# A change to a kernel

A Trainium2 kernel in Tile. Each change is traced through the code before it is run; then its result is given, and at the end why.

## The inputs

From the reference program:

~~~python
kernel_name = 'mk_recurrent_d1_jaxref_r4_863e00'
~~~

The reference program's inputs, by name, type and shape:

~~~text
L0_attn_src: float32 [4, 2048, 256]
L0_attn_Wq: float32 [256, 1024]
L0_attn_bq: float32 [1024]
L0_attn_Wk: float32 [256, 1024]
L0_attn_bk: float32 [1024]
L0_attn_Wv: float32 [256, 1024]
L0_attn_bv: float32 [1024]
L0_attn_Wo: float32 [1024, 256]
L0_attn_bo: float32 [256]
L0_attn_W1: float32 [256, 1024]
L0_attn_b1: float32 [1024]
L0_attn_W2: float32 [1024, 256]
L0_attn_b2: float32 [256]
L0_attn_g1: float32 [256]
L0_attn_be1: float32 [256]
L0_attn_g2: float32 [256]
L0_attn_be2: float32 [256]
L0_ffn_w_gate: float32 [704, 256]
L0_ffn_w_up: float32 [704, 256]
L0_ffn_w_down: float32 [256, 704]
~~~

## The kernel

This version passes the check below. Parts that the changes do not touch are left out, as marked.

~~~python
from contextlib import ExitStack, nullcontext
import concourse.bass as bass
import concourse.tile as tile
from concourse import mybir
from concourse.masks import make_identity
from concourse._compat import with_exitstack
F32 = mybir.dt.float32
BF16 = mybir.dt.bfloat16
U16 = mybir.dt.uint16
AF = mybir.ActivationFunctionType
ALU = mybir.AluOpType
AX = mybir.AxisListType
P = 128
LN_EPS = 1e-5
Z_EPS = 1e-6
BLK = 16
@with_exitstack
def linear_attention_gated_by_fp4_ffn(
    ctx: ExitStack,
    tc: tile.TileContext,
    src: bass.AP,
    Wq: bass.AP,
# ... lines 23 to 41 left out
):
    nc = tc.nc
    B, S, D = src.shape
    HD = Wq.shape[1]
    DH = 64
    FF = W1.shape[1]
    I = w_gate.shape[0]
    ND = D // P
    NH = HD // P
    NF = FF // P
    NI = -(-I // P)
    TAIL = I - (NI - 1) * P
    IH = I // 2
    TB = 2
    T = TB * P
    NB = S // T
    NBLK = B * NB
    HALF = 512
    NSUB = 2 * NB
    const = ctx.enter_context(tc.tile_pool(name="const", bufs=1))
    batch = ctx.enter_context(tc.tile_pool(name="batch", bufs=2))
    work = ctx.enter_context(tc.tile_pool(name="work", bufs=2))
    small = ctx.enter_context(tc.tile_pool(name="small", bufs=4))
    dram = ctx.enter_context(tc.tile_pool(name="dram", bufs=2 * NB, space=bass.MemoryType.DRAM))
    ps = ctx.enter_context(tc.tile_pool(name="ps", bufs=4, space=bass.MemoryType.PSUM))
    pacc = ctx.enter_context(tc.tile_pool(name="pacc", bufs=2, space=bass.MemoryType.PSUM))
    def mm_tile(name):
        return ps.tile([P, 512], F32, tag="mm", name=name)
    def acc_tile(name, tag="acc"):
        return pacc.tile([P, 512], F32, tag=tag, name=name)
    def rows_of(dst, n):
        b, bi = divmod(n, NB)
        return dst[b, bi * T : (bi + 1) * T, :].rearrange("(p j) d -> p j d", j=TB)
    def mm(*args, **kw):
        return tc.keep_in_program_order(nc.tensor.matmul(*args, **kw))
    def tr(*args, **kw):
        return tc.keep_in_program_order(nc.tensor.transpose(*args, **kw))
    in_order = [True]
    class Ordered:
        def __init__(self, engine):
            self.engine = engine
        def __getattr__(self, name):
            op = getattr(self.engine, name)
            def call(*args, **kw):
                ins = op(*args, **kw)
                return tc.keep_in_program_order(ins) if in_order[0] else ins
            return call
    vector, scalar = Ordered(nc.vector), Ordered(nc.scalar)
    x_k = {}
    def load_x(n):
        x_k[n] = work.tile([P, TB, D], F32, tag="x_k", name=f"x_k_{n}")
        nc.sync.dma_start(x_k[n], rows_of(src, n))
    def load_when(dep, t, v, eng=nc.sync):
        if dep is not None:
            first = t[:1, 0, :1] if len(t.shape) == 3 else t[:1, :1]
            nc.gpsimd.tensor_copy(first, dep[:1, :1])
        eng.dma_start(t, v)
    def as_rows(v):
        return v.rearrange("(o f) -> o f", o=1).to_broadcast([P, v.shape[0]])
    load_x(0)
    wk_sb = const.tile([P, ND, HD], F32, name="wk_sb")
    wk_r = Wk.rearrange("(c p) f -> p c f", p=P)
    bk1 = const.tile([P, HD], F32, name="bk1")
    def load_wk(f, eng):
        fs = slice(f * HALF, (f + 1) * HALF)
        eng.dma_start(wk_sb[:, :, fs], wk_r[:, :, fs])
        eng.dma_start(bk1[:, fs], as_rows(bk[fs]))
    load_wk(0, nc.scalar)
    load_x(1)
    load_wk(1, nc.scalar)
    ident = const.tile([P, P], F32, name="ident")
    make_identity(nc, ident)
    warm = mm_tile("warm")
    for _ in range(24):
        tr(warm[:, :P], ident, ident)
    neg_half = const.tile([P, TB], F32, name="neg_half")
    nc.gpsimd.memset(neg_half, -0.5)
    neg_one = const.tile([P, 1], F32, name="neg_one")
    nc.gpsimd.memset(neg_one, -1.0)
    ones = const.tile([P, P], F32, name="ones")
    nc.gpsimd.memset(ones, 1.0)
    wq_sb = const.tile([P, ND, HD], F32, name="wq_sb")
    w1_sb = const.tile([P, ND, FF], F32, name="w1_sb")
    NF2 = NF // 2
    w2_sb = const.tile([P, 7, NF2, P], F32, name="w2_sb")
    W2_OF = {"11": 0, "21": 1, "22": 2, "t1": 3, "t2": 4, "t3": 5, "t4": 6}
    row_tiles = {
        name: const.tile([P, 1, D], F32, name=f"{name}_r")
        for name in ("bo", "g1", "shift", "g2", "be2")
    }
    rows = {name: t.to_broadcast([P, TB, D]) for name, t in row_tiles.items()}
    def by_chunks(w):
        return w.rearrange("(c p) f -> p c f", p=P)
    def load_row(name, v, dep):
        load_when(dep, row_tiles[name][:, 0, :], as_rows(v))
    def w2(q):
        return w2_sb[:, W2_OF[q]]
    def load_w2(dep):
        for q, i, j in (("11", 0, 0), ("t1", 0, 1), ("21", 1, 0), ("22", 1, 1)):
            load_when(
                dep, w2(q), by_chunks(W2)[:, i * NF2 : (i + 1) * NF2, j * P : (j + 1) * P]
            )
    def w2_sums():
        nc.gpsimd.tensor_tensor(w2("t3"), w2("22"), w2("t1"), ALU.subtract)
        nc.gpsimd.tensor_tensor(w2("t1"), w2("t1"), w2("11"), ALU.subtract)
        nc.gpsimd.tensor_tensor(w2("t2"), w2("22"), w2("t1"), ALU.subtract)
        nc.gpsimd.tensor_tensor(w2("t4"), w2("21"), w2("t2"), ALU.subtract)
    later = {
        0: [lambda dep: load_row("bo", bo, dep)],
        2: [lambda dep: load_when(dep, wq_sb, by_chunks(Wq))],
        3: [lambda dep: load_when(dep, w1_sb, by_chunks(W1))],
        4: [
            lambda dep: load_row("g1", g1, dep),
            lambda dep: load_row("shift", be1, dep),
            lambda dep: load_row("g2", g2, dep),
            lambda dep: load_row("be2", be2, dep),
        ],
        5: [lambda dep: load_w2(dep)],
    }
    cols = {}
    def add_b2(dep):
        b2_r = work.tile([P, D], F32, tag="s", name="b2_r", bufs=1)
        load_when(dep, b2_r, as_rows(b2))
        shift = row_tiles["shift"][:, 0, :]
        nc.gpsimd.tensor_tensor(shift, shift, b2_r, ALU.add)
    def small_constants():
        vs = (("bq", bq), ("b1", b1), ("bv", bv), ("g1", g1), ("be1", be1))
        n = sum(v.shape[0] // P for _, v in vs)
        brow = work.tile([n, P], F32, tag="z", name="brow", bufs=1)
        r = 0
        for name, v in vs:
            k = v.shape[0] // P
            nc.sync.dma_start(brow[r : r + k, :], v.rearrange("(c p) -> c p", p=P))
            cols[name] = (r, r + k)
            r += k
        yield
        pb = mm_tile("pb")
        tr(pb[:, :n], brow, ident[:n, :n])
        bcol = const.tile([P, n], F32, name="bcol")
        vector.tensor_copy(bcol, pb[:, :n])
        for name, (lo, hi) in cols.items():
            cols[name] = bcol[:, lo:hi]
        vector.tensor_scalar(cols["bq"], cols["bq"], 1.0, None, ALU.add)
        yield
    low = 1.5 * 2.0**22
    def fp4_scale(x, am, name):
        nb = x.shape[1]
        rs = small.tile([P, I // BLK], F32, tag="rs", name=f"rs_{name}")[:, :nb]
        vector.tensor_reduce(am, x, AX.X, ALU.max, apply_absolute_value=True)
        vector.tensor_scalar(am, am, -1.0 / 6.0, -1e-12, ALU.mult, ALU.min)
        vector.reciprocal(rs, am)
        return rs
    def fp4_grid(x, rs, y, out, name, issue=None):
        fp4_rounded(fp4_scaled(x, rs, y, name, issue), y, out)
    def fp4_scaled(x, rs, y, name, issue=None):
        nb = x.shape[1]
        m = work.tile([P, I // BLK, BLK], BF16, tag="ym", name=f"m_{name}")[:, :nb, :]
        vector.scalar_tensor_tensor(
            y, x, 1.0 - 2.0**-24, rs.unsqueeze(2).to_broadcast([P, nb, BLK]), ALU.mult, ALU.mult
        )
        with tc.issue_after(issue) if issue is not None else nullcontext():
            scalar.activation(m, y, AF.Abs, scale=2.0**22)
        return m
    def fp4_rounded(m, y, out):
        vector.scalar_tensor_tensor(y, m, low, y, ALU.max, ALU.add)
        for dst, lo, hi in out:
            vector.scalar_tensor_tensor(
                dst, m[:, lo:hi, :], low, y[:, lo:hi, :], ALU.max, ALU.subtract
            )
    def blocks(x):
        return x.rearrange("p (k e) -> p k e", e=BLK)
    wgu = const.tile([P, ND, 2 * I], F32, name="wgu")
    wd = const.tile([P, NI, D], F32, name="wd")
    nc.gpsimd.memset(wd[TAIL:, NI - 1, :], 0.0)
    NCH = NI + ND
    XBLK = NI * P // BLK
    grid = const.tile([P, NCH * TB, P], BF16, name="grid")
    scale = const.tile([P, NCH * P // BLK, TB], F32, name="scale")
    nc.gpsimd.memset(scale, 0.0)
    qT = const.tile([P, NCH, T], F32, name="qT")
# ... lines 222 to 224 left out
    def quantize_weight(w, n, name):
        am = small.tile([P, I // BLK], F32, tag="am", name=f"am_{name}")[:, : n // BLK]
        w3 = blocks(w[:, :n])
        rs = fp4_scale(w3, am, name)
        m = fp4_scaled(w3, rs, w3, name)
        yield
        fp4_rounded(m, w3, [(w3, 0, n // BLK)])
        vector.tensor_tensor(
            w3, w3, am.unsqueeze(2).to_broadcast([P, n // BLK, BLK]), ALU.mult
        )
        yield
    def quantize_gu(ks):
        w = work.tile([P, I], F32, tag="h", name=f"wgu_{ks[0]}")
# ... lines 238 to 257 left out
    def load_down():
        w = work.tile([P, ND, I], F32, tag="big", name="w_down")
        nc.sync.dma_start(w, w_down.rearrange("(k p) i -> p k i", p=P))
        return w
    def quantize_down(w, k):
        yield from quantize_weight(w[:, k, :], I, f"wd_{k}")
        for i0 in range(0, NI, 4):
# ... lines 265 to 270 left out
            for lo, hi, rows_ in ((0, n, P),) if i0 + n < NI else ((0, n - 1, P), (n - 1, n, TAIL)):
# ... lines 272 to 274 left out
                )
        yield
    pool = {}
    def stats(x, name, js=range(TB)):
        j0, j1 = js[0], js[-1] + 1
        mv = small.tile([P, TB, 2], F32, tag="mv", name=f"mv_{name}")
        rstd = small.tile([P, TB], F32, tag="rstd", name=f"rstd_{name}")
        for j in js:
            st = small.tile([P, 6], F32, tag="st", name=f"st_{name}_{j}")
            vector.bn_stats(st, x[:, j, :])
            vector.bn_aggr(mv[:, j, :], st)
        vector.tensor_scalar(rstd[:, j0:j1], mv[:, j0:j1, 1], LN_EPS, None, ALU.add)
        pool["last"] = nc.gpsimd.tensor_tensor(
            rstd[:, j0:j1], rstd[:, j0:j1], neg_half[:, j0:j1], ALU.pow
        ).ins
        return mv, rstd
    def normalize(dst, x, mv, rstd):
        for j in range(TB):
            vector.tensor_scalar(
                dst[:, j, :], x[:, j, :], mv[:, j, 0:1], rstd[:, j : j + 1],
                ALU.subtract, ALU.mult,
            )
    def transposes(x, name):
        pt = mm_tile(f"pt_{name}").rearrange("p (c t) -> p c t", c=ND)
        for c in range(ND):
            for j in range(TB):
                tr(
                    pt[:, c, j * P : (j + 1) * P], x[:, j, c * P : (c + 1) * P], ident
                )
        return pt
    xn_d, xnT_d = {}, {}
    keys = {}
    def keys_stats(n):
        if n not in x_k:
            load_x(n)
        return stats(x_k[n], f"0_{n}")
    def keys_norm(n, mv, rstd):
        xn = work.tile([P, TB, D], F32, tag="xn_k", name=f"xn_k_0_{n}", bufs=3)
        normalize(xn, x_k.pop(n), mv, rstd)
        xn_d[n] = dram.tile([P, TB, D], F32, tag="xn_d", name=f"xn_d_{n}")
        nc.sync.dma_start(xn_d[n], xn)
        return xn
    def keys_xnT(n, xn):
        xnT = work.tile([P, ND, T], F32, tag="xnT_k", name=f"xnT_k_0_{n}", bufs=3)
        scalar.copy(xnT, transposes(xn, f"k_{n}"))
        store_xnT(n, xnT)
        return xnT
    def store_xnT(n, xnT):
        xnT_d[n] = dram.tile([P, ND, T], F32, tag="xnT_d", name=f"xnT_d_{n}")
        nc.sync.dma_start(xnT_d[n], xnT)
    def keys_in(b, sub):
        f, bi = divmod(sub, NB)
        n = b * NB + bi
        if f == 0:
            keys[b, sub] = [keys_norm(n, *keys_stats(n))]
        else:
            xn = work.tile([P, TB, D], F32, tag="xn_k", name=f"xn_k_1_{n}", bufs=3)
            xnT = work.tile([P, ND, T], F32, tag="xnT_k", name=f"xnT_k_1_{n}", bufs=3)
            keys[b, sub] = [xn, xnT]
            nc.sync.dma_start(xn, xn_d[n])
            nc.sync.dma_start(xnT, xnT_d[n])
    def keys_apart(b, sub, issue=None):
        f, bi = divmod(sub, NB)
        if f > 0:
            return
        n = b * NB + bi
        half = keys[b, sub][0].bitcast(U16).rearrange("p j (c f h) -> p h c j f", c=ND, h=2)
        apart = work.tile([P, 2, ND, TB, P], U16, tag="e", name=f"apart_{n}", bufs=3)
        with tc.issue_after(issue) if issue is not None else nullcontext():
            for h in range(2):
                scalar.copy(apart[:, h], half[:, h])
        apartT = work.tile([P, 2, ND * T], U16, tag="kk", name=f"apartT_{n}", bufs=3)
        nc.sync.dma_start(
            apartT.rearrange("p h (m t) -> p (h m) t", t=P),
            apart.rearrange("p h c j f -> p (h c j f)"),
            transpose=True,
        )
        keys[b, sub].append(apartT)
    def keys_T(b, sub, issue=None):
        f, bi = divmod(sub, NB)
        if f > 0:
            return
        n = b * NB + bi
        xn, *apartT = keys[b, sub]
        xnT = work.tile([P, ND, T], F32, tag="xnT_k", name=f"xnT_k_0_{n}", bufs=3)
        if apartT:
            with tc.issue_after(issue):
                scalar.copy(
                    xnT.bitcast(U16).rearrange("p c (t h) -> p h (c t)", h=2), apartT[0]
                )
        else:
            scalar.copy(xnT, transposes(xn, f"k_{n}"))
        store_xnT(n, xnT)
        keys[b, sub] = [xn, xnT]
    def key_sums(b, f, tag):
        keys[b, "acc", f] = batch.tile([P, HALF], F32, tag="kacc", name=f"kacc_{b}_{f}")
        keys[b, "pxk", f] = [acc_tile(f"pxk_{b}_{f}_{d}", tag) for d in range(ND)]
    def key_product(xnT, f, j, nm):
        fs = slice(f * HALF, (f + 1) * HALF)
        pk = mm_tile(f"pk_{nm}_{j}")
        for c in range(ND):
            mm(
                pk, xnT[:, c, j * P : (j + 1) * P], wk_sb[:, c, fs],
                start=c == 0, stop=c == ND - 1,
            )
        k1 = work.tile([P, HALF], F32, tag="q1", name=f"k1_{nm}_{j}", bufs=3)
        with tc.issue_after(keys["kh"]) if "kh" in keys else nullcontext():
            vector.tensor_tensor(k1, pk, bk1[:, fs], ALU.add)
        e = work.tile([P, HALF], F32, tag="e", name=f"ek_{nm}_{j}", bufs=3)
        keys["exp"] = scalar.activation(e, k1, AF.Exp, bias=neg_one).ins
        return k1, e
    def key_elu(b, f, k1, e, nm, first):
        kacc = keys[b, "acc", f]
        kk = work.tile([P, HALF], F32, tag="kk", name=f"kk_{nm}", bufs=3)
        ins = vector.scalar_tensor_tensor(kk, e, 1.0, k1, ALU.min, ALU.max)
        if first:
            acc = nc.gpsimd.tensor_copy(kacc, kk)
        else:
            acc = nc.gpsimd.tensor_tensor(kacc, kacc, kk, ALU.add)
        pool["last"] = acc.ins
        return kk, ins.ins
    def key_xk(b, f, xn, j, kk, first, last):
        for d in range(ND):
            mm(keys[b, "pxk", f][d], xn[:, j, d * P : (d + 1) * P], kk, start=first, stop=last)
    def keys_k(b, sub):
        f, bi = divmod(sub, NB)
        xn, xnT = keys[b, sub]
        if bi == 0:
            key_sums(b, f, "pxk")
        kks = []
        for j in range(TB):
            nm = f"{b}_{sub}"
            kk, ins = key_elu(
                b, f, *key_product(xnT, f, j, nm), f"{nm}_{j}", bi == 0 and j == 0
            )
            kks.append(kk)
        keys[b, sub].append(kks)
        return ins
    def keys_xk(b, sub):
        f, bi = divmod(sub, NB)
        xn, _, kks = keys.pop((b, sub))
        for j in range(TB):
            key_xk(b, f, xn, j, kks[j], bi == 0 and j == 0, bi == NB - 1 and j == TB - 1)
    kh, m_sb = {}, {}
    def m_of_half(b, f, dep=None, ahead=False):
        nm = f"{b}_{f}"
        fs = slice(f * HALF, (f + 1) * HALF)
        wv = batch.tile([P, ND, HALF], F32, tag="wv", name=f"wv_{nm}", bufs=1)
        load_when(dep, wv, by_chunks(Wv)[:, :, fs])
        wo = batch.tile([P, 4, D], F32, tag="wo", name=f"wo_{nm}", bufs=1)
        load_when(dep, wo, by_chunks(Wo)[:, 4 * f : 4 * f + 4, :])
        if ahead:
            yield
        if f == 0:
            kh[b] = batch.tile([P, NH, 32], F32, tag="kh", name=f"kh_{b}")
            nc.gpsimd.memset(kh[b], 0.0)
        m = m_sb[b, f] = batch.tile([P, 4, D], F32, tag="m", name=f"m_{nm}", bufs=3)
        kacc = keys.pop((b, "acc", f))
        pxk = keys.pop((b, "pxk", f))
        xk = batch.tile([P, ND, HALF], F32, tag="xk", name=f"xk_{nm}", bufs=1)
        for d in range(ND):
            scalar.copy(xk[:, d, :], pxk[d])
        pks = mm_tile(f"pks_{nm}")
        mm(pks[:1, :], ones[:, 0:1], kacc, start=True, stop=True)
        krow = work.tile([P, HALF], F32, tag="x1T", name=f"krow_{nm}", bufs=1)[:1, :]
        scalar.copy(krow, pks[:1, :])
        k_d = dram.tile([1, HALF], F32, tag="k_d", name=f"k_d_{nm}", bufs=2)
        nc.sync.dma_start(k_d, krow)
        yield
        ksum = work.tile([P, 4, P], F32, tag="x1", name=f"ksum_{nm}")
        nc.sync.dma_start(
            ksum, k_d.rearrange("o (c f) -> o c f", c=4).to_broadcast([P, 4, P])
        )
        own = work.tile([P, 4, P], F32, tag="kk", name=f"own_{nm}", bufs=3)
        kcol = small.tile([P, 4], F32, tag="kcol", name=f"kcol_{nm}")
        vector.tensor_tensor(own, ksum, ident.unsqueeze(1).to_broadcast([P, 4, P]), ALU.mult)
        vector.tensor_reduce(kcol, own, AX.X, ALU.add)
        for i in range(2):
            hs = slice(i * DH, (i + 1) * DH)
            r0 = 2 * f + i
            ins = vector.tensor_copy(kh[b][hs, 4 * f : 4 * f + 4, r0], kcol[hs, :])
            if f > 0:
                keys["kh"] = ins.ins
        yield
        pkv = mm_tile(f"pkv_{nm}")[:, : 4 * DH].rearrange("p (c f) -> p c f", c=4)
        kv = work.tile([P, 4, P], F32, tag="s", name=f"kv_{nm}", bufs=1)
        nc.gpsimd.memset(kv, 0.0)
        for ci in range(4):
            for d in range(ND):
                for h in range(2):
                    cs = slice(ci * P + h * DH, ci * P + (h + 1) * DH)
                    mm(
                        pkv[h * DH : (h + 1) * DH, ci, :], wv[:, d, cs], xk[:, d, cs],
                        start=d == 0, stop=d == ND - 1,
                    )
        for ci in range(4):
            for h in range(2):
                hs = slice(h * DH, (h + 1) * DH)
                c = 4 * f + ci
                vector.scalar_tensor_tensor(
                    kv[hs, ci, hs], ksum[hs, ci, hs], cols["bv"][hs, c : c + 1],
                    pkv[hs, ci, :], ALU.mult, ALU.add,
                )
        yield
        for c2 in range(2):
            pm = mm_tile(f"pm_{nm}_{c2}").rearrange("p (c d) -> p c d", c=2)
            for ci in range(2):
                mm(
                    pm[:, ci, :], kv[:, 2 * c2 + ci, :], wo[:, 2 * c2 + ci, :],
                    start=True, stop=True,
                )
            scalar.copy(m[:, 2 * c2 : 2 * c2 + 2, :], pm)
        yield
    blk = {n: {} for n in range(NBLK)}
    def load_xn(n):
        blk[n]["xn"] = work.tile([P, TB, D], F32, tag="xn", name=f"xn_{n}", bufs=2)
        nc.sync.dma_start(blk[n]["xn"], xn_d[n])
    def attention_addend(n, behind=True):
        xn = blk[n]["xn"]
        with tc.issue_after(pool["last"]) if behind else nullcontext():
            pool["last"] = nc.gpsimd.tensor_tensor(xn, xn, rows["bo"], ALU.add).ins
    def load_xnT(n):
        blk[n]["xnT"] = work.tile([P, ND, T], F32, tag="xnT", name=f"xnT_{n}", bufs=1)
        nc.sync.dma_start(blk[n]["xnT"], xnT_d[n])
    def scales_x(n):
        x3 = blocks(blk[n]["xn"].rearrange("p j d -> p (j d)"))
        blk[n]["rs_x"] = fp4_scale(x3, scale[:, XBLK:, :].rearrange("p k j -> p j k"), f"x_{n}")
    def grid_of_x(n, issue=None):
        xn = blk[n]["xn"]
        y = work.tile([P, TB * D // BLK, BLK], F32, tag="y", name=f"y_{n}", bufs=1)
        per_j = D // BLK
# ... lines 506 to 515 left out
    def scales_h(n, j):
        blk[n]["rs_h", j] = fp4_scale(blocks(blk[n]["h"][j]), scale[:, : I // BLK, j], f"h_{n}_{j}")
    def grid_of_h(n, j, issue=None):
        h3 = blocks(blk[n]["h"][j])
        fp4_grid(
            h3, blk[n].pop(("rs_h", j)), h3, [(blocks(grid_h[:, j, :I]), 0, I // BLK)],
            f"h_{n}_{j}", issue,
        )
    gridT = {}
    def chunks_of(h, x):
        return slice(0 if h else NI, NCH if x else NI)
    def spread_scales(n, h, x):
# ... lines 528 to 531 left out
        sT = work.tile([P, P], F32, tag="scaleT", name=f"scaleT_{n}", bufs=1)
        scalar.copy(sT, ptT)
        s_d = dram.tile([P, P], F32, tag="scale_d", name=f"scale_d_{n}", bufs=2)
# ... lines 535 to 541 left out
    def grid_T(n, lo, hi):
        if n not in gridT:
            gridT[n] = work.tile([P, NCH * TB, P], BF16, tag="gridT", name=f"gridT_{n}", bufs=1)
        nc.sync.dma_start(
            gridT[n][:, lo:hi, :], grid[:, lo:hi, :].rearrange("p m f -> p (m f)"), transpose=True
        )
    def quantized_x(n):
        qx = qT[:, NI:, :]
        t = gridT[n][:, NI * TB :, :].rearrange("p (c j) t -> p c (j t)", j=TB)
        return vector.tensor_tensor(qx, qx, t, ALU.mult)
    def quantized_h(n, j):
        qh = qT[:, :NI, j * P : (j + 1) * P]
        return vector.tensor_tensor(qh, qh, gridT[n][:, j * NI : (j + 1) * NI, :], ALU.mult)
    def gate_up(n):
        blk[n]["h"] = []
        for j in range(TB):
            h = work.tile([P, I], F32, tag="h", name=f"h_{n}_{j}")
            blk[n]["h"].append(h)
            for i in range(2):
                halves = []
                for part in range(2):
                    pg = mm_tile(f"pg_{n}_{j}_{i}_{part}")[:, :IH]
                    lo = part * I + i * IH
                    for c in range(ND):
                        mm(
                            pg, qT[:, NI + c, j * P : (j + 1) * P], wgu[:, c, lo : lo + IH],
                            start=c == 0, stop=c == ND - 1,
                        )
                    halves.append(pg)
                    if part == 0:
                        yield
                hh = h[:, i * IH : (i + 1) * IH]
                scalar.activation(hh, halves[0], AF.Silu)
                ins = vector.tensor_tensor(hh, hh, halves[1], ALU.mult)
                if (j, i) == (1, 0):
                    blk[n]["late"] = ins.ins
                yield
    def down(n, j):
        if j == 0:
            blk[n]["pd"] = acc_tile(f"pd_{n}").rearrange("p (j d) -> p j d", j=TB)
        pd = blk[n]["pd"]
        for i in range(NI):
            mm(
                pd[:, j, :], qT[:, i, j * P : (j + 1) * P], wd[:, i, :], start=i == 0, stop=i == NI - 1
            )
        if j < TB - 1:
            return
        g = work.tile([P, TB, D], F32, tag="g", name=f"g_{n}")
        scalar.activation(g, pd, AF.Silu)
        o = work.tile([P, TB, D], F32, tag="o", name=f"o_{n}")
        x = work.tile([P, TB, D], F32, tag="x", name=f"x_{n}", bufs=1)
        nc.sync.dma_start(x, rows_of(src, n))
        blk[n]["g"], blk[n]["o"], blk[n]["x"] = g, o, x
    def gate_addend(n):
        g, o, x = (blk[n][k] for k in ("g", "o", "x"))
        with tc.issue_after(pool["last"]):
            nc.gpsimd.tensor_tensor(o, g, rows["be2"], ALU.mult)
            nc.gpsimd.tensor_tensor(o, o, x, ALU.add)
            pool["last"] = nc.gpsimd.tensor_tensor(g, g, rows["g2"], ALU.mult).ins
    def ffn_addend(n, behind=True):
        x1 = blk[n]["x1"]
        with tc.issue_after(pool["last"]) if behind else nullcontext():
            nc.gpsimd.tensor_tensor(x1, x1, rows["g1"], ALU.mult)
            pool["last"] = nc.gpsimd.tensor_tensor(x1, x1, rows["shift"], ALU.add).ins
    def q_of(n, first=None):
        xnT = blk[n].pop("xnT")
        zq = work.tile([P, NH, T], F32, tag="big", name=f"zq_{n}")
        blk[n]["zq"] = zq
        behind = None
        for cc in range(0, NH, 2):
            pq = mm_tile(f"pq_{n}_{cc}").rearrange("p (c t) -> p c t", c=2)
            q1 = work.tile([P, 2, T], F32, tag="q1", name=f"q1_{n}_{cc}", bufs=3)
            e = work.tile([P, 2, T], F32, tag="e", name=f"e_{n}_{cc}", bufs=3)
            for ci in range(2):
                c = cc + ci
                for d in range(ND):
                    mm(
                        pq[:, ci, :], wq_sb[:, d, c * P : (c + 1) * P], xnT[:, d, :],
                        start=d == 0, stop=d == ND - 1,
                    )
            for ci in range(2):
                c = cc + ci
                scalar.activation(
                    q1[:, ci, :], pq[:, ci, :], AF.Identity, bias=cols["bq"][:, c : c + 1]
                )
            scalar.activation(e, q1, AF.Exp, bias=neg_one)
            if first is not None and cc == 0:
                behind = first()
            with tc.issue_after(behind.ins) if behind is not None else nullcontext():
                vector.scalar_tensor_tensor(zq[:, cc : cc + 2, :], e, 1.0, q1, ALU.min, ALU.max)
    def sums(n, issue=None):
        zq = blk[n]["zq"]
        khb = kh[n // NB]
        pz = mm_tile(f"pz_{n}")[:, :T]
        for c in range(NH):
            qs = slice(32 * (c % 4), 32 * (c % 4) + 32)
            mm(pz[qs], khb[:, c, :], zq[:, c, :], start=c < 4, stop=c >= 4)
        z = work.tile([P, T], F32, tag="z", name=f"z_{n}", bufs=1)
        with tc.issue_after(issue) if issue is not None else nullcontext():
            vector.tensor_scalar(z, pz, Z_EPS, None, ALU.add)
        ins = vector.reciprocal(z, z)
        z_d = dram.tile([P, T], F32, tag="z_d", name=f"z_d_{n}", bufs=2)
        nc.sync.dma_start(z_d, z)
        zb = blk[n]["zb"] = work.tile([P, NH, T], F32, tag="zb", name=f"zb_{n}", bufs=1)
        by_row = z_d.rearrange("(q r) t -> r q t", q=4)
        for g in range(2):
            for i in range(2):
                nc.sync.dma_start(
                    zb[i * DH : (i + 1) * DH, 4 * g : 4 * g + 4, :],
                    by_row[2 * g + i : 2 * g + i + 1].to_broadcast([DH, 4, T]),
                )
        return ins
    def qz(n):
        zq, zb = blk[n]["zq"], blk[n].pop("zb")
        for g in range(2):
            cs = slice(4 * g, 4 * g + 4)
            ins = vector.tensor_tensor(zq[:, cs, :], zq[:, cs, :], zb[:, cs, :], ALU.mult)
        return ins.ins
    def attention(n):
        zq = blk[n].pop("zq")
        m = [m_sb[n // NB, f] for f in range(2)]
        pa = acc_tile(f"pa_{n}").rearrange("p (j d) -> p j d", j=TB)
        for j in range(TB):
            for c in range(NH):
                mm(
                    pa[:, j, :], zq[:, c, j * P : (j + 1) * P], m[c // 4][:, c % 4, :],
                    start=c == 0, stop=c == NH - 1,
                )
        x1 = work.tile([P, TB, D], F32, tag="x1", name=f"x1_{n}")
        vector.tensor_tensor(x1, blk[n].pop("xn"), pa, ALU.add)
        mv, rstd = stats(x1, f"1_{n}")
        normalize(x1, x1, mv, rstd)
        blk[n]["x1"] = x1
    def x1_T(n):
        x1 = blk[n]["x1"]
        pt = transposes(x1, f"x1_{n}")
        x1T = work.tile([P, ND, T], F32, tag="x1T", name=f"x1T_{n}", bufs=1)
        for c in range(ND):
            ins = scalar.activation(
                x1T[:, c, :], pt[:, c, :], AF.Identity,
                bias=cols["be1"][:, c : c + 1], scale=cols["g1"][:, c : c + 1],
            )
        blk[n]["x1T"] = x1T
        blk[n]["act"] = ins.ins
    def ffn_1(n, chunks=range(NF)):
        x1T = blk[n]["x1T"]
        if "hT" not in blk[n]:
            blk[n]["hT"] = work.tile([P, NF, T], F32, tag="big", name=f"hT_{n}")
        hT = blk[n]["hT"]
        for cc in chunks[::2]:
# ... lines 692 to 705 left out
    def ffn_sums(n):
# ... lines 707 to 711 left out
        t = work.tile([P, 4, NF2, P], F32, tag="zb", name=f"hs_{n}", bufs=1)
# ... lines 713 to 721 left out
    PY_SLOT = {2: (0, 0), 3: (0, 1), 4: (0, 2), 1: (0, 3), 6: (1, 0), 7: (1, 1), 5: (1, 2)}
    def ffn_2(n, to, order=(1, 2, 4, 3, 5, 7, 6)):
        py = blk[n].setdefault("py", {})
        done = blk[n].get("done", 0)
        blk[n]["done"] = to
        for at in range(done, to):
# ... lines 728 to 734 left out
            else:
# ... lines 736 to 739 left out
                }[i]
            mm(
                py[bank][:, slot, :], h[:, c, :], w2(w)[:, c, :], start=c == 0, stop=c == NF2 - 1
            )
    def output(n):
        g, o, x1, py = (blk[n][k] for k in ("g", "o", "x1", "py"))
        s = work.tile([P, TB, D], F32, tag="s", name=f"s_{n}", bufs=1)
        def quarters(t):
            return t.rearrange("p j (h d) -> p (j h) d", h=2)
        def of(bank, slot, n):
            return py[bank][:, slot : slot + 1, :].to_broadcast([P, n, P])
        s4, x4 = quarters(s), quarters(x1)
        vector.tensor_tensor(s4, x4, py[0], ALU.add)
        vector.tensor_tensor(s4[:, :3, :], s4[:, :3, :], of(0, 3, 3), ALU.add)
        vector.tensor_tensor(s4[:, 1:, :], s4[:, 1:, :], of(1, 0, 3), ALU.add)
        vector.tensor_tensor(s4[:, 2:, :], s4[:, 2:, :], of(1, 1, 2), ALU.add)
        vector.tensor_tensor(s4[:, 1::2, :], s4[:, 1::2, :], of(1, 2, 2), ALU.add)
        mv, rstd = stats(s, f"2_{n}")
        for j in range(TB):
            vector.scalar_tensor_tensor(
                s[:, j, :], s[:, j, :], mv[:, j, 0:1], g[:, j, :], ALU.subtract, ALU.mult
            )
        for j in range(TB):
            vector.scalar_tensor_tensor(
                o[:, j, :], s[:, j, :], rstd[:, j : j + 1], o[:, j, :], ALU.mult, ALU.add
            )
        nc.sync.dma_start(rows_of(out, n), o)
    def step(gen, times=1):
        for _ in range(times):
            next(gen, None)
    gate = gate_up(0)
    constants = small_constants()
    xn = keys_norm(0, *keys_stats(0))
    for f in range(2):
        fs = slice(f * HALF, (f + 1) * HALF)
        nc.gpsimd.tensor_scalar(bk1[:, fs], bk1[:, fs], 1.0, None, ALU.add)
        key_sums(0, f, ("pxk", "acc")[f])
    xnT = keys_xnT(0, xn)
    ready = weight = iter(())
    for n in range(NB):
        more = n + 1 < NB
        tiles = [(f, j) for f in range(2) for j in range(TB)]
        k, kk = {}, {}
        def product(i):
            k[i] = key_product(xnT, *tiles[i], f"0_{n}_{tiles[i][0]}")
        def elu(i):
            f, j = tiles[i]
            kk[i], _ = key_elu(0, f, *k[i], f"0_{n}_{f}_{j}", n == 0 and j == 0)
        def onto_xn(i):
            f, j = tiles[i]
            key_xk(0, f, xn, j, kk[i], n == 0 and j == 0, not more and j == TB - 1)
        product(0)
        if more:
            st = keys_stats(n + 1)
        product(1)
        elu(0)
        product(2)
        dep = kk[0]
        elu(1)
        if more:
            xn_next = keys_norm(n + 1, *st)
        elu(2)
        onto_xn(0)
        product(3)
        if 2 * n < 2 * I // P:
            weight = quantize_gu(range(2 * n, min(2 * n + 2, 2 * I // P)))
        step(weight)
        for load in later.get(n, ()):
            load(dep)
        onto_xn(1)
        step(ready)
# ... lines 811 to 813 left out
        elu(3)
        if not more:
            quantized_x(-1)
        if more:
            xnT = keys_xnT(n + 1, xn_next)
        step(weight)
        onto_xn(3)
# ... lines 821 to 848 left out
    for sub in range(2):
# ... lines 850 to 855 left out
    last = NBLK - 1
    def keys_beside(n):
        return n // NB + 1 < B
    def block_addends(n):
        if n > 0 and keys_beside(n - 1):
            ffn_addend(n - 1)
        if n == 0:
            attention_addend(0)
            attention_addend(1)
        elif keys_beside(n - 1):
            attention_addend(n + 1)
    for n in range(NBLK):
        b, bi = divmod(n, NB)
# ... lines 869 to 906 left out
            def values():
                quantized_h(n, 0)
                return quantized_x(n)
# ... lines 910 to 942 left out
        for sub in next_subs if n > 0 else ():
# ... lines 944 to 953 left out
        for sub in next_subs if n == 0 else ():
            keys_in(bn + 1, sub)
        for sub in next_subs[:1]:
# ... lines 957 to 962 left out
        for sub in next_subs[1:]:
# ... lines 964 to 988 left out
        for sub in next_subs[:1]:
# ... lines 990 to 994 left out
_INS = [
# ... lines 996 to 1001 left out
_OUTS = [((4, 2048, 256), "float32")]
def kernel(**inputs):
# ... lines 1004 to 1010 left out
    for name in _INS:
        a = _np.ascontiguousarray(inputs[name])
        arrays[f"in_{name}_dram"] = a
        args.append(nc.dram_tensor(f"in_{name}_dram", a.shape, _mybir.dt.from_np(a.dtype), kind="ExternalInput").ap())
    for i, (shape, dtype) in enumerate(_OUTS):
        dt = _mybir.dt.from_np(_np.dtype(dtype))
        args.append(nc.dram_tensor(f"out_{i}_dram", shape, dt, kind="ExternalOutput").ap())
# ... lines 1018 to 1023 left out
~~~

## The check

Each version is built for the chip and then run in the instruction-level simulator with its race detector on. The run must end, and the outputs must be finite and agree with the reference within bounds. A version can fail by a data race, a semaphore race, a deadlock, NaN or inf, wrong values, a read of memory that it has not written, or a refusal by the build. The simulator fills memory that was never written with NaN and refuses most reads of bytes that still belong to an earlier tile. Tile gives a tile its slot at its first write; tiles of one tag take their slots in the order in which the code first writes them, while other ready work may be reordered; a deadlock over slots is found when the kernel is built.

## Change 1, to the kernel above

~~~diff
--- before.py
+++ after.py
@@ -101,14 +101,29 @@
     load_x(0)
     wk_sb = const.tile([P, ND, HD], F32, name="wk_sb")
     wk_r = Wk.rearrange("(c p) f -> p c f", p=P)
-    bk1 = const.tile([P, HD], F32, name="bk1")
+    row0 = {"k": work.tile([P, 2, HD], F32, tag="big", name="row0_k")}
     def load_wk(f, eng):
         fs = slice(f * HALF, (f + 1) * HALF)
         eng.dma_start(wk_sb[:, :, fs], wk_r[:, :, fs])
-        eng.dma_start(bk1[:, fs], as_rows(bk[fs]))
+        eng.dma_start(row0["k"][:, 0, fs], as_rows(Wk[0, fs]))
     load_wk(0, nc.scalar)
+    nc.scalar.dma_start(row0["k"][:1, 1, :], bk.rearrange("(o f) -> o f", o=1))
     load_x(1)
     load_wk(1, nc.scalar)
+    def load_row0(name, W, v, dep):
+        t = row0[name] = work.tile(
+            [P, 2, HD], F32, name=f"row0_{name}", **dict(q=dict(tag="big"), v=dict(tag="zb", bufs=1))[name]
+        )
+        load_when(dep, t[:, 0, :], as_rows(W[0, :]))
+        load_when(dep, t[:1, 1, :], v.rearrange("(o f) -> o f", o=1))
+    def bias_in_row0(name, w, f, eng):
+        fs = slice(f * HALF, (f + 1) * HALF)
+        for c in (1, 0):
+            eng.tensor_tensor(w[:, c, :], w[:, c, :], row0[name][:, 0, fs], ALU.subtract)
+        scalar.activation(
+            w[:1, 0, :], row0[name][:1, 1, fs], AF.Identity,
+            bias=(nought if name == "v" else ones)[:1, 0:1],
+        )
     ident = const.tile([P, P], F32, name="ident")
     make_identity(nc, ident)
     warm = mm_tile("warm")
@@ -118,8 +133,10 @@
     nc.gpsimd.memset(neg_half, -0.5)
     neg_one = const.tile([P, 1], F32, name="neg_one")
     nc.gpsimd.memset(neg_one, -1.0)
-    ones = const.tile([P, P], F32, name="ones")
+    ones = const.tile([P, TB], F32, name="ones")
     nc.gpsimd.memset(ones, 1.0)
+    nought = const.tile([P, 1], F32, name="nought")
+    nc.gpsimd.memset(nought, 0.0)
     wq_sb = const.tile([P, ND, HD], F32, name="wq_sb")
     w1_sb = const.tile([P, ND, FF], F32, name="w1_sb")
     NF2 = NF // 2
@@ -148,16 +165,37 @@
         nc.gpsimd.tensor_tensor(w2("t4"), w2("21"), w2("t2"), ALU.subtract)
     later = {
         0: [lambda dep: load_row("bo", bo, dep)],
-        2: [lambda dep: load_when(dep, wq_sb, by_chunks(Wq))],
-        3: [lambda dep: load_when(dep, w1_sb, by_chunks(W1))],
+        1: [lambda dep: load_row0("q", Wq, bq, dep)],
+        2: [
+            lambda dep: load_when(dep, wq_sb, by_chunks(Wq)),
+            lambda dep: load_row0("v", Wv, bv, dep),
+        ],
+        3: [
+            lambda dep: load_when(dep, w1_sb, by_chunks(W1)),
+            lambda dep: load_wv(1, dep),
+            lambda dep: wq_bias(0),
+        ],
         4: [
+            lambda dep: wq_bias(1),
+            lambda dep: wv_bias(1),
+            lambda dep: load_wv(0, dep),
             lambda dep: load_row("g1", g1, dep),
             lambda dep: load_row("shift", be1, dep),
             lambda dep: load_row("g2", g2, dep),
             lambda dep: load_row("be2", be2, dep),
         ],
-        5: [lambda dep: load_w2(dep)],
+        5: [lambda dep: wv_bias(0), lambda dep: load_w2(dep)],
     }
+    def wq_bias(f):
+        bias_in_row0("q", wq_sb[:, :, f * HALF : (f + 1) * HALF], f, nc.gpsimd)
+    wv_sb, wv_d = {}, {}
+    def load_wv(f, dep):
+        wv_sb[f] = batch.tile([P, ND, HALF], F32, tag="wv", name=f"wv_{f}", bufs=1)
+        load_when(dep, wv_sb[f], by_chunks(Wv)[:, :, f * HALF : (f + 1) * HALF])
+    def wv_bias(f):
+        bias_in_row0("v", wv_sb[f], f, nc.gpsimd)
+        wv_d[f] = dram.tile([P, ND, HALF], F32, tag=f"wv_d{f}", name=f"wv_d{f}", bufs=1)
+        nc.sync.dma_start(wv_d[f], wv_sb[f])
     cols = {}
     def add_b2(dep):
         b2_r = work.tile([P, D], F32, tag="s", name="b2_r", bufs=1)
@@ -165,7 +203,7 @@
         shift = row_tiles["shift"][:, 0, :]
         nc.gpsimd.tensor_tensor(shift, shift, b2_r, ALU.add)
     def small_constants():
-        vs = (("bq", bq), ("b1", b1), ("bv", bv), ("g1", g1), ("be1", be1))
+        vs = (("b1", b1), ("g1", g1), ("be1", be1))
         n = sum(v.shape[0] // P for _, v in vs)
         brow = work.tile([n, P], F32, tag="z", name="brow", bufs=1)
         r = 0
@@ -181,7 +219,6 @@
         vector.tensor_copy(bcol, pb[:, :n])
         for name, (lo, hi) in cols.items():
             cols[name] = bcol[:, lo:hi]
-        vector.tensor_scalar(cols["bq"], cols["bq"], 1.0, None, ALU.add)
         yield
     low = 1.5 * 2.0**22
     def fp4_scale(x, am, name):
@@ -308,13 +345,20 @@
         if n not in x_k:
             load_x(n)
         return stats(x_k[n], f"0_{n}")
+    def ones_in(xn, eng=None):
+        if eng is None:
+            scalar.copy(xn[:, :, 0], ones)
+        else:
+            eng.memset(xn[:, :, 0], 1.0)
     def keys_norm(n, mv, rstd):
         xn = work.tile([P, TB, D], F32, tag="xn_k", name=f"xn_k_0_{n}", bufs=3)
-        normalize(xn, x_k.pop(n), mv, rstd)
+        normalize(xn, x_k[n], mv, rstd)
         xn_d[n] = dram.tile([P, TB, D], F32, tag="xn_d", name=f"xn_d_{n}")
         nc.sync.dma_start(xn_d[n], xn)
         return xn
-    def keys_xnT(n, xn):
+    def keys_xnT(n, xn, apart=False):
+        if not apart:
+            ones_in(xn)
         xnT = work.tile([P, ND, T], F32, tag="xnT_k", name=f"xnT_k_0_{n}", bufs=3)
         scalar.copy(xnT, transposes(xn, f"k_{n}"))
         store_xnT(n, xnT)
@@ -335,6 +379,8 @@
             nc.sync.dma_start(xnT, xnT_d[n])
     def keys_apart(b, sub, issue=None):
         f, bi = divmod(sub, NB)
+        with tc.issue_after(issue) if issue is not None else nullcontext():
+            ones_in(keys[b, sub][0])
         if f > 0:
             return
         n = b * NB + bi
@@ -363,35 +409,25 @@
                     xnT.bitcast(U16).rearrange("p c (t h) -> p h (c t)", h=2), apartT[0]
                 )
         else:
+            ones_in(xn)
             scalar.copy(xnT, transposes(xn, f"k_{n}"))
         store_xnT(n, xnT)
         keys[b, sub] = [xn, xnT]
     def key_sums(b, f, tag):
-        keys[b, "acc", f] = batch.tile([P, HALF], F32, tag="kacc", name=f"kacc_{b}_{f}")
         keys[b, "pxk", f] = [acc_tile(f"pxk_{b}_{f}_{d}", tag) for d in range(ND)]
     def key_product(xnT, f, j, nm):
-        fs = slice(f * HALF, (f + 1) * HALF)
         pk = mm_tile(f"pk_{nm}_{j}")
-        for c in range(ND):
+        for c in (1, 0):
             mm(
-                pk, xnT[:, c, j * P : (j + 1) * P], wk_sb[:, c, fs],
-                start=c == 0, stop=c == ND - 1,
-            )
-        k1 = work.tile([P, HALF], F32, tag="q1", name=f"k1_{nm}_{j}", bufs=3)
-        with tc.issue_after(keys["kh"]) if "kh" in keys else nullcontext():
-            vector.tensor_tensor(k1, pk, bk1[:, fs], ALU.add)
+                pk, xnT[:, c, j * P : (j + 1) * P], wk_sb[:, c, f * HALF : (f + 1) * HALF],
+                start=c == 1, stop=c == 0,
+            )
         e = work.tile([P, HALF], F32, tag="e", name=f"ek_{nm}_{j}", bufs=3)
-        keys["exp"] = scalar.activation(e, k1, AF.Exp, bias=neg_one).ins
-        return k1, e
-    def key_elu(b, f, k1, e, nm, first):
-        kacc = keys[b, "acc", f]
+        keys["exp"] = scalar.activation(e, pk, AF.Exp, bias=neg_one).ins
+        return pk, e
+    def key_elu(k1, e, nm):
         kk = work.tile([P, HALF], F32, tag="kk", name=f"kk_{nm}", bufs=3)
         ins = vector.scalar_tensor_tensor(kk, e, 1.0, k1, ALU.min, ALU.max)
-        if first:
-            acc = nc.gpsimd.tensor_copy(kacc, kk)
-        else:
-            acc = nc.gpsimd.tensor_tensor(kacc, kacc, kk, ALU.add)
-        pool["last"] = acc.ins
         return kk, ins.ins
     def key_xk(b, f, xn, j, kk, first, last):
         for d in range(ND):
@@ -404,9 +440,7 @@
         kks = []
         for j in range(TB):
             nm = f"{b}_{sub}"
-            kk, ins = key_elu(
-                b, f, *key_product(xnT, f, j, nm), f"{nm}_{j}", bi == 0 and j == 0
-            )
+            kk, ins = key_elu(*key_product(xnT, f, j, nm), f"{nm}_{j}")
             kks.append(kk)
         keys[b, sub].append(kks)
         return ins
@@ -418,9 +452,11 @@
     kh, m_sb = {}, {}
     def m_of_half(b, f, dep=None, ahead=False):
         nm = f"{b}_{f}"
-        fs = slice(f * HALF, (f + 1) * HALF)
-        wv = batch.tile([P, ND, HALF], F32, tag="wv", name=f"wv_{nm}", bufs=1)
-        load_when(dep, wv, by_chunks(Wv)[:, :, fs])
+        if wv_sb.get(f) is not None:
+            wv = wv_sb.pop(f)
+        else:
+            wv = batch.tile([P, ND, HALF], F32, tag="wv", name=f"wv_{nm}", bufs=1)
+            nc.sync.dma_start(wv, wv_d[f])
         wo = batch.tile([P, 4, D], F32, tag="wo", name=f"wo_{nm}", bufs=1)
         load_when(dep, wo, by_chunks(Wo)[:, 4 * f : 4 * f + 4, :])
         if ahead:
@@ -429,32 +465,20 @@
             kh[b] = batch.tile([P, NH, 32], F32, tag="kh", name=f"kh_{b}")
             nc.gpsimd.memset(kh[b], 0.0)
         m = m_sb[b, f] = batch.tile([P, 4, D], F32, tag="m", name=f"m_{nm}", bufs=3)
-        kacc = keys.pop((b, "acc", f))
         pxk = keys.pop((b, "pxk", f))
         xk = batch.tile([P, ND, HALF], F32, tag="xk", name=f"xk_{nm}", bufs=1)
         for d in range(ND):
             scalar.copy(xk[:, d, :], pxk[d])
+        yield
         pks = mm_tile(f"pks_{nm}")
-        mm(pks[:1, :], ones[:, 0:1], kacc, start=True, stop=True)
-        krow = work.tile([P, HALF], F32, tag="x1T", name=f"krow_{nm}", bufs=1)[:1, :]
-        scalar.copy(krow, pks[:1, :])
-        k_d = dram.tile([1, HALF], F32, tag="k_d", name=f"k_d_{nm}", bufs=2)
-        nc.sync.dma_start(k_d, krow)
-        yield
-        ksum = work.tile([P, 4, P], F32, tag="x1", name=f"ksum_{nm}")
-        nc.sync.dma_start(
-            ksum, k_d.rearrange("o (c f) -> o c f", c=4).to_broadcast([P, 4, P])
-        )
-        own = work.tile([P, 4, P], F32, tag="kk", name=f"own_{nm}", bufs=3)
-        kcol = small.tile([P, 4], F32, tag="kcol", name=f"kcol_{nm}")
-        vector.tensor_tensor(own, ksum, ident.unsqueeze(1).to_broadcast([P, 4, P]), ALU.mult)
-        vector.tensor_reduce(kcol, own, AX.X, ALU.add)
+        for ci in range(4):
+            mm(
+                pks[:, ci : ci + 1], xk[:1, 0, ci * P : (ci + 1) * P], ones[:1, :1],
+                start=True, stop=True,
+            )
         for i in range(2):
             hs = slice(i * DH, (i + 1) * DH)
-            r0 = 2 * f + i
-            ins = vector.tensor_copy(kh[b][hs, 4 * f : 4 * f + 4, r0], kcol[hs, :])
-            if f > 0:
-                keys["kh"] = ins.ins
+            vector.tensor_copy(kh[b][hs, 4 * f : 4 * f + 4, 2 * f + i], pks[hs, :4])
         yield
         pkv = mm_tile(f"pkv_{nm}")[:, : 4 * DH].rearrange("p (c f) -> p c f", c=4)
         kv = work.tile([P, 4, P], F32, tag="s", name=f"kv_{nm}", bufs=1)
@@ -467,14 +491,9 @@
                         pkv[h * DH : (h + 1) * DH, ci, :], wv[:, d, cs], xk[:, d, cs],
                         start=d == 0, stop=d == ND - 1,
                     )
-        for ci in range(4):
-            for h in range(2):
-                hs = slice(h * DH, (h + 1) * DH)
-                c = 4 * f + ci
-                vector.scalar_tensor_tensor(
-                    kv[hs, ci, hs], ksum[hs, ci, hs], cols["bv"][hs, c : c + 1],
-                    pkv[hs, ci, :], ALU.mult, ALU.add,
-                )
+        for h in range(2):
+            hs = slice(h * DH, (h + 1) * DH)
+            scalar.copy(kv[hs, :, hs], pkv[hs])
         yield
         for c2 in range(2):
             pm = mm_tile(f"pm_{nm}_{c2}").rearrange("p (c d) -> p c d", c=2)
@@ -610,7 +629,6 @@
         behind = None
         for cc in range(0, NH, 2):
             pq = mm_tile(f"pq_{n}_{cc}").rearrange("p (c t) -> p c t", c=2)
-            q1 = work.tile([P, 2, T], F32, tag="q1", name=f"q1_{n}_{cc}", bufs=3)
             e = work.tile([P, 2, T], F32, tag="e", name=f"e_{n}_{cc}", bufs=3)
             for ci in range(2):
                 c = cc + ci
@@ -619,16 +637,11 @@
                         pq[:, ci, :], wq_sb[:, d, c * P : (c + 1) * P], xnT[:, d, :],
                         start=d == 0, stop=d == ND - 1,
                     )
-            for ci in range(2):
-                c = cc + ci
-                scalar.activation(
-                    q1[:, ci, :], pq[:, ci, :], AF.Identity, bias=cols["bq"][:, c : c + 1]
-                )
-            scalar.activation(e, q1, AF.Exp, bias=neg_one)
+            scalar.activation(e, pq, AF.Exp, bias=neg_one)
             if first is not None and cc == 0:
                 behind = first()
             with tc.issue_after(behind.ins) if behind is not None else nullcontext():
-                vector.scalar_tensor_tensor(zq[:, cc : cc + 2, :], e, 1.0, q1, ALU.min, ALU.max)
+                vector.scalar_tensor_tensor(zq[:, cc : cc + 2, :], e, 1.0, pq, ALU.min, ALU.max)
     def sums(n, issue=None):
         zq = blk[n]["zq"]
         khb = kh[n // NB]
@@ -769,12 +782,16 @@
             next(gen, None)
     gate = gate_up(0)
     constants = small_constants()
-    xn = keys_norm(0, *keys_stats(0))
+    st = keys_stats(0)
+    xn = work.tile([P, TB, D], F32, tag="xn_k", name="xn_first", bufs=3)
+    normalize(xn, x_k[0], *st)
+    ones_in(xn, vector)
+    bias_in_row0("k", wk_sb[:, :, :HALF], 0, vector)
+    keys_norm(0, *st)
+    bias_in_row0("k", wk_sb[:, :, HALF:], 1, nc.gpsimd)
     for f in range(2):
-        fs = slice(f * HALF, (f + 1) * HALF)
-        nc.gpsimd.tensor_scalar(bk1[:, fs], bk1[:, fs], 1.0, None, ALU.add)
         key_sums(0, f, ("pxk", "acc")[f])
-    xnT = keys_xnT(0, xn)
+    xnT = keys_xnT(0, xn, True)
     ready = weight = iter(())
     for n in range(NB):
         more = n + 1 < NB
@@ -784,7 +801,7 @@
             k[i] = key_product(xnT, *tiles[i], f"0_{n}_{tiles[i][0]}")
         def elu(i):
             f, j = tiles[i]
-            kk[i], _ = key_elu(0, f, *k[i], f"0_{n}_{f}_{j}", n == 0 and j == 0)
+            kk[i], _ = key_elu(*k[i], f"0_{n}_{f}_{j}")
         def onto_xn(i):
             f, j = tiles[i]
             key_xk(0, f, xn, j, kk[i], n == 0 and j == 0, not more and j == TB - 1)
~~~

### Trace

1. The diff, hunk by hunk.
   - `bk1` goes. `row0["k"]` takes a `big` slot, and `load_row0` and `bias_in_row0` are added.
   - `ones` shrinks to [P, TB]; `nought` is added.
   - `later` gains row-0 loads, `wq_bias`, `load_wv` and `wv_bias`. `wv_sb` holds tiles of tag `wv` (bufs=1), and `wv_d` holds DRAM copies.
   - `bq` and `bv` leave `small_constants`.
   - `ones_in` writes column 0 of `xn`. `keys_norm` no longer pops `x_k`. `keys_xnT`, `keys_apart` and `keys_T` call `ones_in`.
   - `kacc`, `k1` and `keys["kh"]` go. `Exp` and the elu read PSUM `pk`.
   - `m_of_half` takes `wv` from `wv_sb` or `wv_d`, and gets key sums from row 0 of `xk`.
   - `q_of` drops `q1` and reads `pq`.
   - The prologue normalizes `xn_first` and applies the k bias.

2. Algebra. A normalized row sums to zero, so feature 0 equals minus the sum of the others. Subtracting row 0 from every row of W removes feature 0's contribution, and the freed row (partition 0, chunk 0) carries bias times 1. In `bias_in_row0` the loop `for c in (1, 0)` subtracts, then the ScalarE activation overwrites `w[:1, 0, :]` with the bias, plus 1 for q and k, plus 0 for v. That agrees with the removed `+1.0` on `bk1` and `bq`.

3. Does the residual lose feature 0? `keys_norm` writes `xn` and starts `nc.sync.dma_start(xn_d[n], xn)` before any `ones_in`. Tile orders the later one-column write behind that read, so `xn_d` stays raw. For n=0 a separate `xn_first` carries the ones, while `keys_norm(0, *st)` stores a clean copy. `xnT_d` carries ones, which is what `q_of` with the biased `wq_sb` needs. Closed by those lines.

4. Does keeping `x_k[n]` cause a wrong reuse? `keys_stats` loads only if n is absent, and with f == 0 each n occurs once. `x_k[0]` is read twice, both times before `x_k_2` is loaded. No stale handle is read there.

5. Sub-blocks with f = 1 read raw `xn_d`. `ones_in` stands in `keys_apart` before `if f > 0: return`. Whether every f = 1 sub calls `keys_apart` is in left-out lines, so this stays open and carries no weight.

6. Operands. `scalar.activation(e, pk, ...)` reads PSUM, which is legal. `scalar_tensor_tensor(kk, e, 1.0, pk, ...)` has one PSUM tensor input; the Trainium skill's PSUM page allows a VectorE instruction at most one. The same holds for `zq` with `pq`. The GpSimd subtractions touch `wk_sb`, `wq_sb`, `wv_sb` and `row0`, all SBUF. The `pks` product has K=1, M=128, N=1 into columns 0 to 3 of one bank; each is a complete one-matmul group, so clearing bits over the bank harms no pending sum. These are legal.

7. Slots of `big` and `zb`. HD = 1024, so `row0` is 2*1024*4 = 8192 bytes; `zq` is 8*256*4 = 8192 as well, and `zb` equal. `row0_k` is done in the prologue. `row0_q` lives from n=1 to `wq_bias(1)` at n=4. `row0_v` holds `zb` from n=2 to `wv_bias(0)` at n=5, before any printed `sums`. Nothing circular shows. SBUF shrinks through `bk1`, `kacc` and `q1`.

8. PSUM lifetime. `pk` now lives until `elu`. In the first phase `product(0)`, `product(1)`, `elu(0)`, `product(2)` leaves at most two or three open tiles of `mm`, with four slots, and `elu` needs no further `mm` tile. It closes on the printed order.

9. Tag `wv`, one slot, by trip.
   - n=3: `load_wv(1, dep)` sets `wv_sb[1]` to tile wv_1, which takes the slot at `load_when`'s GpSimd copy.
   - n=4: `wv_bias(1)` edits wv_1 and stores it to `wv_d[1]`. Then `load_wv(0, dep)` makes wv_0, whose first write needs wv_1's release.
   - n=5: `wv_bias(0)` edits wv_0 and stores it to `wv_d[0]`.
   
   Is wv_1 finished once stored? Its release depends on all of its accessors, so later uses of the handle count.

10. Who uses the handle? `m_of_half(0, 0)` runs `if wv_sb.get(f) is not None: wv = wv_sb.pop(f)` and gets wv_0, as intended. `m_of_half(0, 1)` asks `wv_sb.get(1)`. Neither `wv_bias` nor `load_wv(0, ...)` removes entry 1; the only removal in the changed code is this `pop`. The name `wv_sb` is introduced by the diff, so unchanged left-out lines cannot clear it. The test is true and `wv` becomes wv_1, not a fresh tile loaded from `wv_d[1]`. The `pkv` matmuls of half 1 then read `wv[:, d, cs]` from wv_1. Half 1 of batch 0 has to run, since `attention` reads `m_sb[n // NB, f]` for both f.

11. Consequence. wv_1 cannot be released until the `pkv_0_1` matmuls finish, yet wv_0 needs that same slot at n=4. Can the half-1 matmuls come first? They need `xk_0_1`, and `xk` has bufs=1. Half 0 gets there first: `xk_0_0` holds the slot until `pkv_0_0` has read it. `pkv_0_0` multiplies by wv_0. The cycle is: wv_0's first write waits for wv_1's release; the release waits for `pkv_0_1`; that waits for `xk_0_1`; that waits for `xk_0_0`'s release; that waits for `pkv_0_0`; that waits for wv_0.

12. Could reordering escape? `mm` keeps matmuls in program order, which also puts `pkv_0_0` before `pkv_0_1`. First writes of one tag follow code order, so wv_0 must follow wv_1 and `xk_0_1` must follow `xk_0_0`. The ScalarE activation in `wv_bias(0)` adds another blocker wherever `in_order` holds. No schedule breaks the loop.

13. Later batches: both entries are popped by then, so `m_of_half(1, f)` would take fresh tiles from `wv_d`; the fault belongs to batch 0 alone. If the slot had been handed over anyway, half 1 would read another tile's bytes, but release accounting prevents that handover.

14. Weighing. The algebra, operands, other slots and PSUM tiles close; the `keys_apart` calls stay unseen. The stale `wv_sb[1]` handle creates a slot cycle that is certain on every schedule and is met when the slots are assigned, before any value exists. The forecast is a deadlock over the `wv` slot, found at build.

Verdict before the run: it deadlocks (chance of passing: 4 in 100).

### Result

The version deadlocked.

~~~text
DeadlockException: Deadlock detected!
Tile x_1_1603 (needed by I-1604, InstDMACopy from kernel.py::612) is waiting for a slot of tag 'x' of pool 'work' (bufs=1); all of that tag's slots are held by x_0_1280.
Tile kh_2_5375 (needed by I-5376, InstMemset from kernel.py::466) is waiting for a slot of tag 'kh' of pool 'batch' (bufs=2); all of that tag's slots are held by kh_0_903, kh_1_2425.
Tile xnT_1_1107 (needed by I-1108, InstDMACopy from kernel.py::517) is waiting for a slot of tag 'xnT' of pool 'work' (bufs=1); all of that tag's slots are held by xnT_0_884.
Tile xn_2_1329 (needed by I-1330, InstDMACopy from kernel.py::510) is waiting for a slot of tag 'xn' of pool 'work' (bufs=2); all of that tag's slots are held by xn_0_813, xn_1_882.
Tile wv_0_603 (needed by I-604, InstTensorCopy from kernel.py::97) is waiting for a slot of tag 'wv' of pool 'batch' (bufs=1); all of that tag's slots are held by wv_1_504.
Tile x_k_9_1003 (needed by I-1004, InstDMACopy from kernel.py::93) is waiting for a slot of tag 'x_k' of pool 'work' (bufs=2); all of that tag's slots are held by x_k_7_751, x_k_8_986.
Tile kv_0_1_1176 (needed by I-1177, InstMemset from kernel.py::485) is waiting for a slot of tag 's' of pool 'work' (bufs=1); all of that tag's slots are held by kv_0_0_952.
If the tiles on a line above must be live at the same time, raise bufs= for their tag or give some of them another tag.
  line 1035, in kernel: with _tile.TileContext(nc) as tc:
~~~

## Trying a fix

Steps 10 and 11 found this: the line "Tile wv_0_603" waits at `load_when`'s copy for tag 'wv', bufs=1, held by wv_1_504. A repair must drop the superseded entry 1 once `wv_d[1]` is written; `load_wv`, where the single slot changes hands, is the natural place.

~~~diff
--- before.py
+++ after.py
@@ -191,4 +191,5 @@
     wv_sb, wv_d = {}, {}
     def load_wv(f, dep):
+        wv_sb.clear()
         wv_sb[f] = batch.tile([P, ND, HALF], F32, tag="wv", name=f"wv_{f}", bufs=1)
         load_when(dep, wv_sb[f], by_chunks(Wv)[:, :, f * HALF : (f + 1) * HALF])
~~~

With entry 1 gone, the last use of wv_1 is the store in `wv_bias(1)`, so wv_0 gets the slot. `m_of_half(0, 1)` then makes a fresh tile from `wv_d[1]` after `pkv_0_0`, as the old kernel did from `Wv`. No space is added. The remaining risk is a second fault that the deadlock hid, chiefly an f = 1 block that never reaches `ones_in`, or a left-out use of the shrunken `ones`. Chance of passing: 83 in 100.

The patched version passed the check.

The pass confirms that ending wv_1 at its store removes the slot cycle; the patched version was not run on a chip. It cures the fault: half 1 of batch 0 now loads a fresh tile from `wv_d[1]`, so nothing of the change is lost beyond keeping wv_1 for direct reuse. Dropping entry 1 in `wv_bias`, after its store, would be another place. The try says that a repair must drop entry 1, which is too strict: the message also offers a larger `bufs` for the tag, which would take one more slot of space and was not tried. The try's two remaining risks, both guesses at left-out lines, did not show.

## Why change 1 failed

The deciding rule comes from Tile's release accounting: a slot is freed only after every accessor of its tile, so a stale Python handle that is used later prolongs the tile's life. The earlier kernel was protected because each `m_of_half` allocated its own `wv` tile, in order of use.

On a chip. The build stops while the instructions are being ordered, so no program exists and nothing reaches a chip.

The trace in hindsight. The forecast was right. Steps 9 to 11 decided it. The message confirms the pair wv_0 and wv_1. It does not list tag `xk`, the link step 11 uses; the code supports that link, and `mm` order in step 12 closes the cycle without it.

Step 4 is false in a count: "`x_k[0]` is read twice". It is read by three calls: `keys_stats(0)`, `normalize(xn, x_k[0], *st)` and `keys_norm(0, *st)`. All precede the load of x_k_2, so its conclusion stands.

Step 5 rested on left-out lines and said so. The failing run does not settle it; the patched version passed with those lines.

To carry over. When a change keeps a tile's handle for a later use, check that this use does not wait, through data, program order or another slot, for a tile that needs the same slot. Where no such wait exists the handle may be kept: the patched version still uses `wv_0` in `m_of_half(0, 0)` after its store to `wv_d[0]`.
